# Layer 0: output stores moved from the Activation queue to the SP queue, with SP's step loads issued four steps ahead

A Trainium2 kernel in raw Bass, reviewed for correctness before it was run.

## The reference

~~~python
import numpy as np
import jax
import jax.numpy as jnp
def _softmax(x, axis=-1):
    return jax.nn.softmax(x, axis=axis)
def _gelu(x):
    return jax.nn.gelu(x, approximate=True)
def _silu(x):
    return jax.nn.silu(x)
def _sigmoid(x):
    return jax.nn.sigmoid(x)
def _layernorm(x, axis=-1, eps=1e-5):
    m = jnp.mean(x, axis=axis, keepdims=True)
    v = jnp.var(x, axis=axis, keepdims=True)
    return (x - m) / jnp.sqrt(v + eps)
def _scatter_add(tgt, idx, src, axis=0):
    return tgt.at[idx].add(src)
def _segment_sum(src, seg, n):
    return jax.ops.segment_sum(src, seg, n)
kernel_name = 'mk_conv_preact_d2_conv_nchw512_d85425'
def setup_inputs(seed: int = 0):
    np.random.seed(seed)
    _w = jnp.asarray
    def _rec_inputs():
        import jax
        import jax.numpy as jnp
        _gk = jax.random.key(seed)
        x = -0.000125 + 0.9999 * jax.random.normal(jax.random.fold_in(_gk, 1), (16, 512, 64, 64), jnp.float32)
        return x
    x = _rec_inputs()
    def _L0_conv_setup():
        import jax, jax.numpy as jnp
        import numpy as np
        B, C, H, W, K = (16, 512, 64, 64, 7)
        LN_EPS = 1e-05
        key = jax.random.key(seed)
        ks = jax.random.split(key, 6)
        x = jax.random.normal(ks[0], (B, C, H, W), dtype=jnp.float32)
        K_w = jax.random.normal(ks[1], (K * K, C), dtype=jnp.float32) * 0.02
        K_b = jnp.zeros((K * K,), dtype=jnp.float32)
        conv0_w = jax.random.normal(ks[2], (C, C), dtype=jnp.float32) * 0.02
        conv0_b = jnp.zeros((C,), dtype=jnp.float32)
        ln_w = jnp.ones((C, K, K), dtype=jnp.float32)
        ln_b = jnp.zeros((C, K, K), dtype=jnp.float32)
        conv1_w = jax.random.normal(ks[3], (C, C), dtype=jnp.float32) * 0.02
        conv1_b = jnp.zeros((C,), dtype=jnp.float32)
        return {'x': x, 'K_w': K_w, 'K_b': K_b, 'conv0_w': conv0_w, 'conv0_b': conv0_b, 'ln_w': ln_w, 'ln_b': ln_b, 'conv1_w': conv1_w, 'conv1_b': conv1_b}
    _L0_conv_all = _L0_conv_setup()
    _L0_conv_in = {k: v for k, v in _L0_conv_all.items() if k in ('K_w', 'K_b', 'conv0_w', 'conv0_b', 'ln_w', 'ln_b', 'conv1_w', 'conv1_b', )}
    del _L0_conv_all
    def _L1_conv_setup():
        import jax, jax.numpy as jnp
        import numpy as np
        IN_CH = OUT_CH = M1 = M2 = 64
        B, S1, S2 = (16, 512, 64)
        key = jax.random.key(seed)
        kx, k1, k2 = jax.random.split(key, 3)
        scale = 1.0 / (IN_CH * OUT_CH)
        x = jax.random.normal(kx, (B, S1, S2, M2), dtype=jnp.float32)
        weights1 = scale * jax.random.normal(k1, (IN_CH, OUT_CH, M1, M2), dtype=jnp.float32)
        weights2 = scale * jax.random.normal(k2, (IN_CH, OUT_CH, M1, M2), dtype=jnp.float32)
        return {'x': x, 'weights1': weights1, 'weights2': weights2}
    _L1_conv_all = _L1_conv_setup()
    _L1_conv_in = {k: v for k, v in _L1_conv_all.items() if k in ('weights1', 'weights2', )}
    del _L1_conv_all
    return {
        "x": x,
        "L0_conv_K_w": _L0_conv_in["K_w"],
        "L0_conv_K_b": _L0_conv_in["K_b"],
        "L0_conv_conv0_w": _L0_conv_in["conv0_w"],
        "L0_conv_conv0_b": _L0_conv_in["conv0_b"],
        "L0_conv_ln_w": _L0_conv_in["ln_w"],
        "L0_conv_ln_b": _L0_conv_in["ln_b"],
        "L0_conv_conv1_w": _L0_conv_in["conv1_w"],
        "L0_conv_conv1_b": _L0_conv_in["conv1_b"],
        "L1_conv_weights1": _L1_conv_in["weights1"],
        "L1_conv_weights2": _L1_conv_in["weights2"],
    }
def reference(x, L0_conv_K_w, L0_conv_K_b, L0_conv_conv0_w, L0_conv_conv0_b, L0_conv_ln_w, L0_conv_ln_b, L0_conv_conv1_w, L0_conv_conv1_b, L1_conv_weights1, L1_conv_weights2):
    import jax
    import jax.numpy as jnp
    def _L0_conv_ref(x, K_w, K_b, conv0_w, conv0_b, ln_w, ln_b, conv1_w, conv1_b):
        import jax, jax.numpy as jnp
        import numpy as np
        B, C, H, W, K = (16, 512, 64, 64, 7)
        LN_EPS = 1e-05
        b, c, h, w = x.shape
        kk = K_w.shape[0]
        k = int(round(kk ** 0.5))
        hw = h * w
        query = x.reshape(b, c, hw)
        key = jnp.einsum('bchw,oc->bohw', x, K_w) + K_b[None, :, None, None]
        key = key.reshape(b, kk, hw).transpose(0, 2, 1)
        key = jax.nn.softmax(key, axis=1)
        filters = jnp.einsum('bcn,bnk->bck', query, key).reshape(b, c, k, k)
        filters = jnp.einsum('bcij,oc->boij', filters, conv0_w) + conv0_b[None, :, None, None]
        mean = jnp.mean(filters, axis=(1, 2, 3), keepdims=True)
        var = jnp.var(filters, axis=(1, 2, 3), keepdims=True)
        filters = (filters - mean) * jax.lax.rsqrt(var + LN_EPS)
        filters = filters * ln_w[None] + ln_b[None]
        filters = jax.nn.relu(filters)
        filters = jnp.einsum('bcij,oc->boij', filters, conv1_w) + conv1_b[None, :, None, None]
        wgt = filters.reshape(b * c, 1, k, k)
        x_r = x.reshape(1, b * c, h, w)
        pad = k // 2
        out = jax.lax.conv_general_dilated(x_r, wgt, window_strides=(1, 1), padding=[(pad, pad), (pad, pad)], feature_group_count=b * c, dimension_numbers=('NCHW', 'OIHW', 'NCHW'))
        return out.reshape(b, c, h, w)
    def _L1_conv_ref(x, weights1, weights2):
        import jax, jax.numpy as jnp
        import numpy as np
        IN_CH = OUT_CH = M1 = M2 = 64
        B, S1, S2 = (16, 512, 64)
        in_ch, out_ch, m1, m2 = weights1.shape
        b, s1 = (x.shape[0], x.shape[1])
        x_ft = jnp.fft.fft2(x.astype(jnp.complex64))
        w1 = weights1.astype(jnp.complex64)
        w2 = weights2.astype(jnp.complex64)
        out1 = jnp.einsum('bixy,ioxy->boxy', x_ft[:, :m1, :m2, :], w1)
        out2 = jnp.einsum('bixy,ioxy->boxy', x_ft[:, -m1:, :m2, :], w2)
        pad = jnp.zeros((b, s1 - 2 * m1, m2, out_ch), dtype=jnp.complex64)
        out_ft = jnp.concatenate([out1, pad, out2], axis=1)
        return jnp.real(jnp.fft.ifft2(out_ft)).astype(jnp.float32)
    def _gn(v, G=32, eps=1e-5):
        B_, C_, H_, W_ = v.shape
        g = v.reshape(B_, G, C_ // G, H_, W_)
        m = jnp.mean(g, axis=(2, 3, 4), keepdims=True)
        s = jnp.var(g, axis=(2, 3, 4), keepdims=True)
        return ((g - m) / jnp.sqrt(s + eps)).reshape(v.shape)
    def _ln_c(v, eps=1e-6):
        m = jnp.mean(v, axis=1, keepdims=True)
        s = jnp.var(v, axis=1, keepdims=True)
        return (v - m) / jnp.sqrt(s + eps)
    def _ln_t(v, eps=1e-5):
        m = jnp.mean(v, axis=-1, keepdims=True)
        s = jnp.var(v, axis=-1, keepdims=True)
        return (v - m) / jnp.sqrt(s + eps)
    def _to_tokens(v):
        B_, C_, H_, W_ = v.shape
        return v.reshape(B_, C_, H_ * W_).transpose(0, 2, 1)
    def _from_tokens(t, like):
        B_, C_, H_, W_ = like.shape
        return t.transpose(0, 2, 1).reshape(B_, C_, H_, W_)
    x = x + _L0_conv_ref(_gn(x), L0_conv_K_w, L0_conv_K_b, L0_conv_conv0_w, L0_conv_conv0_b, L0_conv_ln_w, L0_conv_ln_b, L0_conv_conv1_w, L0_conv_conv1_b)
    x = x + _L1_conv_ref(_gn(x), L1_conv_weights1, L1_conv_weights2)
    return x
_drawn_inputs = setup_inputs
def setup_inputs(seed=0):
    import zlib
    import numpy as np
    out = dict(_drawn_inputs(seed))
    spreads = {'L0_conv_K_b': (0.0, 2.0),
     'L0_conv_conv0_b': (0.0, 0.1),
     'L0_conv_ln_w': (1.0, 0.2),
     'L0_conv_ln_b': (0.0, 0.1),
     'L0_conv_conv1_b': (0.0, 0.1)}
    factors = {'L1_conv_weights1': 200.0, 'L1_conv_weights2': 200.0}
    for name, (base, spread) in spreads.items():
        noise = np.random.default_rng([zlib.crc32(name.encode()), seed]).standard_normal(out[name].shape)
        drawn = base * np.exp(spread * noise) if base else spread * noise
        out[name] = jnp.asarray(drawn.astype(out[name].dtype))
    for name, factor in factors.items():
        out[name] = (out[name] * factor).astype(out[name].dtype)
    return out
~~~

## The kernel before

This version passed the check below.

Parts that the change does not touch are left out, as marked.

~~~python
import numpy as np
from contextlib import ExitStack
import concourse.bass as bass
from concourse import mybir
from concourse.alu_op_type import AluOpType as ALU
F32 = mybir.dt.float32
ACT = mybir.ActivationFunctionType
AX = mybir.AxisListType
P = 128
B, C, H, W = 16, 512, 64, 64
HW = H * W
K = 7
TAPS = K * K
PAD = K // 2
T = C // P
GN_EPS = 1e-5
LN_EPS = 1e-5
GN_CH = 16
EROWS = 8
KBLK = H // EROWS + 1
WP = W + 2 * PAD
ERUN = KBLK * WP
XCH = EROWS * ERUN
COPIES = 4
LOADED = 2
QCH = P // (COPIES * EROWS)
QUADS = P // (QCH * EROWS)
SLOTS = QCH * QUADS
G = C // SLOTS
JQ = 2
BAND = 3 * EROWS - 1
BROW = COPIES * BAND * JQ
WIN = 2 * EROWS * JQ
XR = 4
WR = 4
GH = G // 2
TK = 64
HALF = HW // 2
NB = 512
PE_AT = {0: ["mean"], 1: ["var"], 3: ["logit_bias", "logits0"], 4: ["logits1", "logits2"],
         5: ["logits3"], 6: ["peer_max"], 8: ["total"],
         18: ["taps"], 19: ["conv0"], 20: ["ln_mean"], 21: ["ln_var"], 23: ["conv1"], 24: ["bias_fold"]}
for _n in range(9):
    PE_AT.setdefault(9 + _n, [])[:0] = ([f"gather{2 * _n}"] + ([f"gather{2 * _n + 1}"] if _n < 8 else []))
DVE_AT = {0: ["group_mean"], 1: ["group_var"], 2: ["group_rstd"], 3: ["logit_bias", "logits0"],
          4: ["logits1", "logits2"], 5: ["logits3", "logit_max"], 6: ["peer_max"],
          17: ["normalise"], 18: ["taps"], 19: ["conv0"], 20: ["ln_mean"], 21: ["ln_var"], 22: ["ln_relu"],
          23: ["conv1"]}
for _n in range(8):
    DVE_AT[9 + _n] = ["total"] * (_n == 0) + [f"turned{2 * _n}", f"turned{2 * _n + 1}"]
STATS_AT = 24
XP_AT = {1 + 2 * u: u for u in range(2 * T)}
EXP_AT = 7
ROOT_AT, LN_ROOT_AT = 1, 21
BORDER_AT = {4 + 2 * u: u for u in range(2 * T)}
IMAGE_AT = 18
BAND_AT = 25
BANDS_IN = 28
AHEAD = 2
EXPAND_AHEAD = 3
ETURN_AT = [9, 11, 13, 15]
def layer0(nc, x_in, y_out, xpad, band, kw_t, k_b, c0_t, c0_b, c1_t, c1_b, ln_w, ln_b, consts, batches):
    with ExitStack() as ctx:
        def sb(name, shape):
            return ctx.enter_context(nc.sbuf_tensor(name, shape, F32))
        def sem(name):
            return ctx.enter_context(nc.semaphore(name))
        xt = sb("xt", [P, T, HW])
        xp = sb("xp", [P, EROWS, KBLK, WP])
        z = sb("z", [P, HALF])
        e_t = sb("e_t", [P, 2, NB])
        x_t = sb("x_t", [P, 2, C])
        kw = sb("kw", [P, T, TK])
        kws = sb("kws", [P, T, TK])
        kb2 = sb("kb2", [P, 1])
        c0 = sb("c0", [P, T, C])
        c1 = sb("c1", [P, T, C])
        c0b = sb("c0b", [P, T])
        c1b = sb("c1b", [P, T])
        lnw = sb("lnw", [P, T, TAPS])
        lnb = sb("lnb", [P, T, TAPS])
        ident = sb("ident", [P, P])
        group_avg = sb("group_avg", [P, P])
        all_avg = sb("all_avg", [P, P])
        peer = sb("peer", [P, P])
        both = sb("both", [P, P])
        fold = sb("fold", [P, TAPS])
        slot_sel = sb("slot_sel", [P, T, P])
        step_mask = sb("step_mask", [P, G])
        stats = sb("stats", [P, T, HW // NB, 6])
        mv = sb("mv", [P, T, 2])
        mean = sb("mean", [P, T])
        dev = sb("dev", [P, T])
        var = sb("var", [P, T])
        root = sb("root", [P, T])
        rstd = sb("rstd", [P, T])
        newt = sb("newt", [P, T])
        zbias = sb("zbias", [P, 1])
        zmax = sb("zmax", [P, 1])
        nzmax = sb("nzmax", [P, 1])
        esum = sb("esum", [P, 1])
        rsum = sb("rsum", [P, 1])
        taps_n = sb("taps_n", [P, C])
        fil = sb("fil", [P, T, TAPS])
        fil0 = sb("fil0", [P, T, TAPS])
        fstat = sb("fstat", [P, 6])
        fmv = sb("fmv", [P, 2])
        ln_s = sb("ln_s", [P, 6])
        fsum = sb("fsum", [P, T])
        fmask = sb("fmask", [P, T, G])
        bandw = sb("bandw", [P, T, COPIES, BAND, JQ])
        cbias = sb("cbias", [P, G])
        xs = sb("xs", [P, XR, QUADS, ERUN])
        bands = sb("bands", [P, G * QUADS, WIN])
        ws = sb("ws", [P, WR, QUADS, 2, QCH, WIN // 2])
        ch_mask = sb("ch_mask", [P, QCH])
        stage = sb("stage", [P, 2, 2, NB])
        def bank(name):
            return ctx.enter_context(nc.psum_tensor(name, [P, NB], F32))
        conv_ps = [bank("conv_ps0"), bank("conv_ps1")]
        turn_ps = [bank("turn_ps0"), bank("turn_ps1")]
        eturn_ps = bank("eturn_ps")
        taps_ps = bank("taps_ps")
        small_ps = bank("small_ps")
        bias_ps = bank("bias_ps")
        mean_ps, var_ps = small_ps[:, 0:T], small_ps[:, T:2 * T]
        zb_ps, peer_ps, tot_ps = small_ps[:, 8:9], small_ps[:, 10:11], small_ps[:, 12:13]
        lnm_ps, lnv_ps = small_ps[:, 14:15], small_ps[:, 16:17]
        fil_ps = small_ps[:, 32:32 + T * TAPS].rearrange("p (t k) -> p t k", t=T)
        fil2_ps = small_ps[:, 256:256 + T * TAPS].rearrange("p (t k) -> p t k", t=T)
        consts_in = sem("consts_in")
        x_in_s = [sem(f"x_loaded{t}") for t in range(T)]
        x_padded = sem("x_padded")
        pads_set = sem("pads_set")
        xp_stored = [sem("xp_stored0"), sem("xp_stored1")]
        band_stored = sem("band_stored")
        bands_in = [sem("bands_in0"), sem("bands_in1")]
        expanded = sem("expanded")
        xs_in = [sem(f"xs_in{i}") for i in range(XR)]
        xs_clear = sem("xs_clear")
        shifted = sem("shifted")
        step_done = sem("step_done")
        evacuated = sem("evacuated")
        stored = [sem("stored0"), sem("stored1")]
        passed = sem("passed")
        pool_passed = sem("pool_passed")
        sp_passed = sem("sp_passed")
        dve_step = sem("dve_step")
        act_root = sem("act_root")
        act_exp = sem("act_exp")
        act_eturn = sem("act_eturn")
        s_stat = sem("s_stat")
        s_dev = sem("s_dev")
        s_var = sem("s_var")
        s_kws = sem("s_kws")
        s_z = sem("s_z")
        s_zmax = sem("s_zmax")
        s_nzmax = sem("s_nzmax")
        s_rsum = sem("s_rsum")
        s_xt = sem("s_xt")
        s_tapsn = sem("s_tapsn")
        s_fil = sem("s_fil")
        s_fmv = sem("s_fmv")
        s_lndev = sem("s_lndev")
        s_lnvar = sem("s_lnvar")
        s_relu = sem("s_relu")
        s_fmask = sem("s_fmask")
        s_band = sem("s_band")
        cbias_set = sem("cbias_set")
        pe_step = {n: sem("pe_" + n) for n in ("mean", "var", "zbias", "logits", "peer", "total", "eturn",
                                                "xturn", "taps", "fold", "conv0", "lnm", "lnv", "conv1", "cbias")}
        NCONST = 16 * 17
        RIMS = 7
        block = ctx.enter_context(nc.Block())
        def over_batches(eng, body, peeled=1):
            body(None)
            if batches > peeled:
                with eng.Fori(0, batches - peeled) as b:
                    body(b)
            for b in range(max(batches - peeled, 0), batches):
                body(b)
        def plan(b):
            if b is None:
                return False, 0
            if isinstance(b, int) and b == batches - 1:
                return True, None
            return True, b + 1
        @block.sync
        def _(sp):
            for dst, src in ((kw, kw_t), (kb2, k_b), (c0, c0_t), (c1, c1_t), (c0b, c0_b), (c1b, c1_b),
                             (lnw, ln_w), (lnb, ln_b), (ident, consts["ident"]), (group_avg, consts["group_avg"]),
                             (all_avg, consts["all_avg"]), (peer, consts["peer"]), (both, consts["both"]),
                             (fold, consts["fold"]), (slot_sel, consts["slot_sel"]), (step_mask, consts["step_mask"]),
                             (ch_mask, consts["ch_mask"])):
                sp.dma_start(dst[:], src).then_inc(consts_in, 16)
            sp.wait_ge(xs_clear, 1)
            def load_bands(b, h):
                if not (isinstance(b, int) and b == 0):
                    sp.wait_ge(expanded, b * (2 * G) - 2 * G + 2 * GH * (h + 1) + 2)
                    sp.sem_inc(sp_passed, 1)
                sp.wait_ge(band_stored, b * (16 * T) + 16 * T)
                sp.sem_inc(sp_passed, 1)
                for j in range(COPIES):
                    for ch in range(QCH):
                        off = (GH * h * SLOTS + ch) * BROW + j * BAND * JQ
                        row = band[b, off:off + WIN]
                        src = bass.AP(row.tensor, row.offset, [[JQ, EROWS], [QCH * BROW, GH * QUADS], [1, WIN]])
                        p0 = (j * QCH + ch) * EROWS
                        sp.dma_start(bands[p0:p0 + EROWS, GH * QUADS * h:GH * QUADS * (h + 1), :], src
                                     ).then_inc(bands_in[h], 16)
            def load_step(b, g):
                sp.wait_ge(step_done, b * G + g + 1)
                img = xpad[b, g * SLOTS * XCH:(g + 1) * SLOTS * XCH].rearrange("(q p w) -> p q w", q=QUADS, w=ERUN)
                for j in range(LOADED):
                    sp.dma_start(xs[32 * j:32 * j + 32, g % XR, :, 0:ERUN - j], img[:, :, j:ERUN]).then_inc(xs_in[g % XR], 16)
            def batch(b, last):
                for half in range(2):
                    sp.wait_ge(xp_stored[half], b * (16 * T) + 16 * T)
                for g in range(G):
                    load_step(b, g)
                    if g == XR - 1:
                        load_bands(b, 1)
                    if g == BANDS_IN and not last:
                        load_bands(b + 1, 0)
            load_bands(0, 0)
            with sp.Fori(0, batches - 1) as b:
                batch(b, False)
            batch(batches - 1, True)
        @block.gpsimd
        def _(pool):
            nc.gpsimd.memset(xs[:], 0.0).then_inc(xs_clear, 1)
            nc.gpsimd.memset(bandw[:], 0.0).then_inc(xs_clear, 1)
            def load_image(b, u):
                t, part = u // 2, slice(HALF * (u % 2), HALF * (u % 2) + HALF)
                pool.dma_start(xt[:, t, part], x_in[b, t * P:(t + 1) * P].rearrange("c h w -> c (h w)")[:, part]
                               ).then_inc(x_in_s[t], 16)
            def expand(b, g):
                if g % GH == 0:
                    pool.wait_ge(bands_in[g // GH], b * (16 * COPIES * QCH) + 16 * COPIES * QCH)
                pool.wait_ge(step_done, b * G + g + 1 + XR - WR)
                for s in range(2):
                    lo = (1 - s) * EROWS * JQ
                    win = bands[:, QUADS * g:QUADS * (g + 1), lo:lo + WIN // 2]
                    nc.gpsimd.tensor_tensor(ws[:, g % WR, :, s], win.unsqueeze(2).broadcast_to([P, QUADS, QCH, WIN // 2]),
                                            ch_mask[:].unsqueeze(1).unsqueeze(3).broadcast_to([P, QUADS, QCH, WIN // 2]),
                                            ALU.mult).then_inc(expanded, 1)
            def border(b, u):
                t, half = divmod(u, 2)
                pool.wait_ge(s_kws, b + 1)
                if u >= 2:
                    pool.wait_ge(xp_stored[half], b * (16 * T) + 16 * t)
                    pool.sem_inc(pool_passed, 1)
                lo = 4 * half
                rims = [xp[:, lo:lo + 4, :, 0:PAD], xp[:, lo:lo + 4, :, WP - PAD:WP]]
                if half == 0:
                    rims += [xp[:, 0:4, KBLK - 1, PAD:WP - PAD]]
                else:
                    rims += [xp[:, EROWS - PAD:EROWS, 0, PAD:WP - PAD], xp[:, 4:EROWS - PAD, KBLK - 1, PAD:WP - PAD]]
                for rim in rims:
                    nc.gpsimd.tensor_scalar(rim, rim, 0.0, mean[:, t:t + 1], ALU.mult, ALU.add).then_inc(pads_set, 1)
                pool.wait_ge(x_padded, b * (2 * T) + u + 1)
                pool.wait_ge(pads_set, b * (RIMS * T) + RIMS * t + (RIMS if half else 3) + 1)
                dst = xpad[b].rearrange("(g s h w) -> h s g w", g=G, s=SLOTS, h=2)[half, 4 * t:4 * t + 4]
                pool.dma_start(dst, xp[:, lo:lo + 4].rearrange("p e k w -> p (e k w)")).then_inc(xp_stored[half], 16)
            def prep_at(b, g):
                if g in BORDER_AT:
                    border(b, BORDER_AT[g])
                if IMAGE_AT <= g < IMAGE_AT + 2 * T and not (isinstance(b, int) and b == batches - 1):
                    if g == IMAGE_AT:
                        pool.wait_ge(pe_step["xturn"], 32 * b + 32)
                        pool.wait_ge(x_padded, b * (2 * T) + 2 * T)
                    load_image(b + 1, g - IMAGE_AT)
                if g == BAND_AT:
                    pool.wait_ge(s_band, b + 1)
                    for t in range(T):
                        dst = band[b].rearrange("(g s w) -> s g w", g=G, s=SLOTS)[4 * t:4 * t + 4]
                        pool.dma_start(dst, bandw[:, t].rearrange("p j u q -> p (j u q)")).then_inc(band_stored, 16)
            def body(b):
                conv, a = plan(b)
                for g in range(G):
                    if conv and g + EXPAND_AHEAD < G:
                        expand(b, g + EXPAND_AHEAD)
                    elif a is not None and g + EXPAND_AHEAD >= G:
                        expand(a, g + EXPAND_AHEAD - G)
                    if a is not None:
                        prep_at(a, g)
            pool.sem_inc(expanded, 2)
            nc.gpsimd.memset(xp[:], 0.0).then_inc(pads_set, 1)
            pool.wait_ge(pads_set, 1)
            for u in range(2 * T):
                load_image(0, u)
            over_batches(pool, body, peeled=2)
        @block.scalar
        def _(act):
            act.wait_ge(consts_in, NCONST)
            act.sem_inc(evacuated, 2)
            for s in range(2):
                act.sem_inc(stored[s], 16)
            def pad_copy(b, u):
                t, half = divmod(u, 2)
                act.wait_ge(x_in_s[t], b * 32 + 32)
                if u >= 2 or not (isinstance(b, int) and b == 0):
                    act.wait_ge(xp_stored[half], b * (16 * T) + 16 * t)
                src = xt[:, t, :].rearrange("p (k h w) -> p h k w", h=EROWS, w=W)
                for lo, hi, k in ((0, 4, 0),) if half == 0 else ((4, EROWS - PAD, 0), (EROWS - PAD, EROWS, 1)):
                    rows = src[:, 0:EROWS - PAD] if k == 0 else src[:, EROWS - PAD:EROWS]
                    rows = rows[:, ::-1][:, lo - (EROWS - PAD) * k:hi - (EROWS - PAD) * k]
                    ins = nc.scalar.copy(xp[:, lo:hi, k:k + KBLK - 1, PAD:PAD + W], rows)
                ins.then_inc(x_padded, 1)
            def evacuate(b, g):
                s = (g // 2) % 2
                act.wait_ge(step_done, b * G + g + 1 + XR)
                if g == 0:
                    act.wait_ge(pe_step["cbias"], b + 1)
                    nc.scalar.copy(cbias[:], bias_ps[:, 0:G]).then_inc(cbias_set, 1)
                    act.wait_ge(cbias_set, b + 1)
                if g % 2 == 0:
                    act.wait_ge(stored[s], b * (16 * EROWS * G // 4) + 16 * EROWS * (g // 4) + 16)
                nc.scalar.activation(stage[:, s, g % 2, :], conv_ps[g % 2][:], ACT.Identity,
                                     bias=cbias[:, g:g + 1]).then_inc(evacuated, 1)
                if g % 2:
                    act.wait_ge(evacuated, b * G + g + 1 + 2)
                    img = y_out[b].rearrange("(s g) (k e) w -> e s g k w", g=G, e=EROWS)
                    for e in range(EROWS):
                        act.dma_start(img[e, :, g - 1:g + 1], stage[e::EROWS, s].rearrange("p g (k w) -> p g k w", w=W)
                                      ).then_inc(stored[s], 16)
            def prep_at(b, g):
                if g in XP_AT:
                    pad_copy(b, XP_AT[g])
                if g == ROOT_AT:
                    act.wait_ge(s_var, b + 1)
                    nc.scalar.activation(root[:], var[:], ACT.Sqrt).then_inc(act_root, 1)
                if g == EXP_AT:
                    act.wait_ge(s_nzmax, b + 1)
                    nc.scalar.activation(z[:], z[:], ACT.Exp, bias=nzmax[:, 0:1], accum_out=esum[:, 0:1]).then_inc(act_exp, 1)
                if g in ETURN_AT:
                    r = ETURN_AT.index(g)
                    act.wait_ge(pe_step["eturn"], 4 * b + r + 1)
                    if r >= 2:
                        act.wait_ge(pe_step["taps"], b * 16 + 4 * (r - 1))
                    nc.scalar.copy(e_t[:, r % 2, :], eturn_ps[:]).then_inc(act_eturn, 1)
                if g == LN_ROOT_AT:
                    act.wait_ge(s_lnvar, b + 1)
                    nc.scalar.activation(ln_s[:, 3:4], ln_s[:, 2:3], ACT.Sqrt).then_inc(act_root, 1)
            def body(b):
                conv, a = plan(b)
                for g in range(G):
                    if conv:
                        evacuate(b, g)
                    if a is not None:
                        prep_at(a, g)
            over_batches(act, body)
            for s in range(2):
                act.wait_ge(stored[s], batches * 16 * EROWS * G // 4 + 16)
        @block.vector
        def _(dve):
            dve.wait_ge(consts_in, NCONST)
            dve.wait_ge(xs_clear, 2)
            v = nc.vector
            n = [0]
            base = [0]
            def done(ins):
                ins.then_inc(dve_step, 1)
                n[0] += 1
            def settle():
                dve.wait_ge(dve_step, base[0] + n[0])
            def shift(b, g):
                half = LOADED * QCH * EROWS
                dve.wait_ge(xs_in[g % XR], b * (16 * LOADED * G // XR) + 16 * LOADED * (g // XR + 1))
                v.tensor_copy(xs[half:2 * half, g % XR, :, 0:ERUN - LOADED], xs[0:half, g % XR, :, LOADED:ERUN]
                              ).then_inc(shifted, 1)
            def stats_of(b, i):
                t, k = divmod(i, HW // NB)
                if k == 0:
                    dve.wait_ge(x_in_s[t], b * 32 + 32)
                done(v.bn_stats(stats[:, t, k, :], xt[:, t, k * NB:(k + 1) * NB]))
            def stats_end(b):
                settle()
                dve.sem_inc(passed, 1)
                for t in range(T):
                    done(v.bn_aggr(mv[:, t, :], stats[:, t].rearrange("p i s -> p (i s)")))
                settle()
                dve.sem_inc(s_stat, 1)
            def group_mean(b):
                dve.wait_ge(pe_step["mean"], b + 1)
                dve.wait_ge(pads_set, RIMS * T * b + 1)
                done(v.tensor_copy(mean[:], mean_ps))
                settle()
                done(v.tensor_tensor(dev[:], mv[:, :, 0], mean[:], ALU.subtract))
                settle()
                done(v.tensor_tensor(dev[:], dev[:], dev[:], ALU.mult))
                settle()
                v.tensor_tensor(dev[:], dev[:], mv[:, :, 1], ALU.add).then_inc(s_dev, 1)
            def group_var(b):
                dve.wait_ge(pe_step["var"], b + 1)
                v.tensor_scalar(var[:], var_ps, GN_EPS, None, ALU.add).then_inc(s_var, 1)
            def group_rstd(b):
                dve.wait_ge(act_root, 2 * b + 1)
                done(v.reciprocal(rstd[:], root[:]))
                settle()
                done(v.tensor_tensor(newt[:], rstd[:], rstd[:], ALU.mult))
                dve.wait_ge(s_var, b + 1)
                settle()
                done(v.tensor_tensor(newt[:], newt[:], var[:], ALU.mult))
                settle()
                done(v.tensor_scalar(newt[:], newt[:], -0.5, 1.5, ALU.mult, ALU.add))
                settle()
                done(v.tensor_tensor(rstd[:], rstd[:], newt[:], ALU.mult))
                settle()
                for t in range(T):
                    done(v.tensor_scalar(kws[:, t, :], kw[:, t, :], rstd[:, t:t + 1], None, ALU.mult))
                settle()
                dve.sem_inc(s_kws, 1)
            def logit_bias(b):
                dve.wait_ge(pe_step["zbias"], b + 1)
                done(v.tensor_tensor(zbias[:], kb2[:], zb_ps, ALU.subtract))
                settle()
            def logits(b, i):
                dve.wait_ge(pe_step["logits"], 4 * b + i + 1)
                v.tensor_scalar(z[:, i * NB:(i + 1) * NB], turn_ps[i % 2][:], zbias[:, 0:1], None, ALU.add).then_inc(s_z, 1)
            def logit_max(b):
                dve.wait_ge(s_z, 4 * b + 4)
                v.tensor_reduce(zmax[:], z[:], AX.X, ALU.max).then_inc(s_zmax, 1)
            def peer_max(b):
                dve.wait_ge(pe_step["peer"], b + 1)
                done(v.tensor_tensor(nzmax[:], zmax[:], peer_ps, ALU.max))
                settle()
                v.tensor_scalar(nzmax[:], nzmax[:], -1.0, None, ALU.mult).then_inc(s_nzmax, 1)
            def total(b):
                dve.wait_ge(pe_step["total"], b + 1)
                v.reciprocal(rsum[:], tot_ps).then_inc(s_rsum, 1)
# ... lines 432 to 488 left out
            def conv1(b):
# ... lines 490 to 500 left out
                for j in range(K):
                    done(v.tensor_copy(bandw[:, :, j % COPIES, EROWS + 1:EROWS + 1 + K, j // COPIES], rows[:, :, :, j]))
                settle()
                dve.sem_inc(s_band, 1)
# ... lines 505 to 520 left out
            def body(b):
# ... lines 522 to 524 left out
                else:
                    more = not (isinstance(a, int) and a == batches - 1)
                    n[0], base[0] = 0, a * DVE_STEPS + chunks + T
                for g in range(G):
                    if conv and g + AHEAD < G:
                        shift(b, g + AHEAD)
                    elif a is not None and g + AHEAD >= G:
                        shift(a, g + AHEAD - G)
                    if a is not None:
                        for name in DVE_AT.get(g, ()):
                            pieces[name](a)
# ... lines 536 to 547 left out
        def _(pe):
            mm = nc.tensor.matmul
            pe.wait_ge(consts_in, NCONST)
            pe.sem_inc(step_done, XR)
            def conv_step(b, g, s):
                if s == 0:
                    pe.wait_ge(shifted, b * G + g + 1)
                    pe.wait_ge(expanded, b * (2 * G) + 2 * g + 2 + 2)
                    pe.wait_ge(evacuated, b * G + g + 1)
                out = conv_ps[g % 2]
                for jq in range(JQ):
                    for q in range(QUADS):
                        lhs = ws[:, g % WR, q, s].rearrange("p c (e q) -> p (c e) q", q=JQ)[:, :, jq]
                        rhs = xs[:, g % XR, q, :].rearrange("p (k w) -> p k w", w=WP)[
                            :, s:s + KBLK - 1, COPIES * jq:COPIES * jq + W]
                        ins = mm(out[32 * q:32 * q + 32, :], lhs, rhs, start=s == 0 and jq == 0, stop=s == 1 and jq == JQ - 1)
# ... lines 564 to 593 left out
            def gather(b, i):
# ... lines 595 to 600 left out
                if i < 16:
                    for h in range(2):
                        if i:
                            pe.wait_ge(s_xt, 32 * b + 2 * (i - 1) + h + 1)
                        elif h == 0:
                            pe.wait_ge(s_z, 4 * b + 4)
                        for t in range(T):
# ... lines 608 to 639 left out
            def bias_fold(b):
                pe.wait_ge(s_fmask, b + 1)
                if not (isinstance(b, int) and b == 0):
                    pe.wait_ge(cbias_set, b)
                for t in range(T):
# ... lines 645 to 654 left out
            def body(b):
                conv, a = plan(b)
                for g in range(G):
                    work = PE_AT.get(g, ()) if a is not None else ()
                    if conv:
                        conv_step(b, g, 0)
# ... lines 661 to 667 left out
DVE_STEPS = 84
def layer0_constants():
# ... lines 670 to 677 left out
    for t in range(T):
        slot_sel[:, t, :] = (4 * t + i[:, None] // G == i[None] // EROWS)
    step_mask = (i[:, None] % G == np.arange(G)[None]).astype(f)
    ident = np.eye(P, dtype=f)
    ch_mask = (i[:, None] // EROWS % QCH == np.arange(QCH)[None]).astype(f)
    return {"ch_mask": ch_mask, "ident": ident, "group_avg": group_avg, "all_avg": np.full((P, P), 1 / P, f), "peer": peer,
            "both": ident + peer, "fold": fold, "slot_sel": slot_sel, "step_mask": step_mask}
# ... lines 685 to 696 left out
FCH = 64
HALFK = H // 2 + 1
SGRP = FCH // GN_CH
RI = 2
SPEC = W * RI
KQ = 16
def forward(nc, y_out, spec, consts, batches):
    with ExitStack() as ctx:
        def sb(name, shape):
            return ctx.enter_context(nc.sbuf_tensor(name, shape, F32))
        def sem(name):
            return ctx.enter_context(nc.semaphore(name))
        img = sb("img", [P, 2, FCH, W])
        zh = sb("zh", [P, 2, 2, FCH, HALFK])
        xh = sb("xh", [P, 2, HALFK, SPEC])
# ... lines 712 to 722 left out
        h_ps = [ctx.enter_context(nc.psum_tensor(f"h_ps{i}", [P, NB], F32)) for i in range(2)]
        w_ps = [ctx.enter_context(nc.psum_tensor(f"w_ps{i}", [P, NB], F32)) for i in range(2)]
        s_ps = ctx.enter_context(nc.psum_tensor("s_ps", [P, NB], F32))
# ... lines 726 to 738 left out
        NH = FCH // 4
        NW = HALFK // 3
        STEPS = 20
# ... lines 742 to 747 left out
        def _(sp):
            for dst, src in ((half_avg, consts["half_avg"]), (fh, consts["fh"]), (fw, consts["fw"])):
                sp.dma_start(dst[:], src).then_inc(consts_in, 16)
            def body(b, k, b0):
                sp.wait_ge(img_used, b + 1)
                for blk in range(2):
                    lo = blk * (C - FCH)
                    sp.dma_start(img[FCH * blk:FCH * (blk + 1), k], y_out[b, lo:lo + FCH].rearrange("c h w -> h c w")
                                 ).then_inc(img_in[k], 16)
            pairs(sp, body)
# ... lines 758 to 766 left out
        def _(dve):
            v = nc.vector
            counts = []
            def body(b, k, b0):
# ... lines 771 to 776 left out
                dve.wait_ge(img_in[k], b0 * 16 + 32)
                flat = img[:, k].rearrange("p c w -> p (c w)")
                size = GN_CH * W
                for g in range(SGRP):
# ... lines 781 to 841 left out
        def _(pe):
# ... lines 843 to 845 left out
            def body(b, k, b0):
# ... lines 847 to 851 left out
                for i in range(NH):
                    pe.wait_ge(zh_done, b * NH + i + 1)
                    for c in range(4):
                        for r in range(RI):
                            ins = mm(h_ps[i % 2][FCH * r:FCH * r + FCH, 2 * HALFK * c:2 * HALFK * (c + 1)],
                                     img[:, k, 4 * i + c, :], fh[:, r, :], start=True, stop=True)
                    ins.then_inc(h_done, 1)
                pe.wait_ge(h_done, b * NH + NH)
# ... lines 860 to 869 left out
def mix(nc, w1, w2, spec, mixed, cols, consts, batches):
    with ExitStack() as ctx:
        def sb(name, shape):
            return ctx.enter_context(nc.sbuf_tensor(name, shape, F32))
        def sem(name):
            return ctx.enter_context(nc.semaphore(name))
# ... lines 876 to 884 left out
        m_ps = [ctx.enter_context(nc.psum_tensor(f"m_ps{i}", [P, NB], F32)) for i in range(2)]
        c_ps = [ctx.enter_context(nc.psum_tensor(f"c_ps{i}", [P, NB], F32)) for i in range(2)]
# ... lines 887 to 895 left out
        y_copied = sem("y_copied")
        y_out = sem("y_out")
        yt_in = sem("yt_in")
        passed = sem("m_passed")
# ... lines 900 to 902 left out
        NC = batches * P // NB
        RB = RI * batches
# ... lines 905 to 911 left out
        def _(sp):
# ... lines 913 to 929 left out
            with sp.Fori(0, HALFK // 4 - 1) as i:
                for j in range(4):
# ... lines 932 to 936 left out
                    load_spec(kx + 1, j % 2)
                    sp.wait_ge(y_out, kx * 128)
                    sp.sem_inc(passed, 1)
                    sp.wait_ge(c_done, kx * NC)
                    load_mixed(kx - 1)
            for kx in range(HALFK - 4, HALFK + 1):
# ... lines 943 to 945 left out
                if kx + 1 < HALFK:
                    sp.wait_ge(turned, kx)
                    load_spec(kx + 1, (kx + 1) % 2)
                sp.wait_ge(y_out, kx * 128)
                sp.sem_inc(passed, 1)
                sp.wait_ge(c_done, kx * NC)
                load_mixed(kx - 1)
        @block.vector
        def _(dve):
# ... lines 955 to 957 left out
            def body(kx, par, ring, first):
                a_row, b_row = (0, 1) if first else (1, 0)
                a, bb = rows_a[:, ring], rows_b[:, ring]
                if isinstance(kx, int):
                    dve.wait_ge(w0_in, 32)
                    bb, b_row = a, 0
                elif first:
                    dve.wait_ge(w_in[ring], 16 * (kx - 1 - 2 * ring) + 64)
                a = a[:, :, W * a_row:W * (a_row + 1)]
# ... lines 967 to 984 left out
        def _(act):
# ... lines 986 to 991 left out
            def mix_out(kx):
                for i in range(4):
                    act.wait_ge(mixed_done, 4 * kx + i + 1 + 4)
                    if i == 0:
                        act.wait_ge(y_out, kx * 128)
                    nc.scalar.copy(yk[:, 4 * i:4 * i + 4].rearrange("p s c -> p (s c)"), m_ps[i % 2][:]
                                   ).then_inc(y_copied, 1)
                act.wait_ge(y_copied, 4 * kx + 4 + 2)
                dst = mixed[kx].rearrange("(s q r) b c -> q r b s c", q=4, r=RI)
                for q in range(4):
                    for r in range(RI):
                        p0 = q * 32 + r * batches
                        act.dma_start(dst[q, r], yk[p0:p0 + batches]).then_inc(y_out, 16)
            def inverse_out(kx):
                for i in range(NC):
# ... lines 1007 to 1061 left out
def backward(nc, y_out, cols, consts, batches):
    with ExitStack() as ctx:
        def sb(name, shape):
            return ctx.enter_context(nc.sbuf_tensor(name, shape, F32))
        def sem(name):
            return ctx.enter_context(nc.semaphore(name))
# ... lines 1068 to 1070 left out
        ps = [ctx.enter_context(nc.psum_tensor(f"d_ps{i}", [P, NB], F32)) for i in range(4)]
# ... lines 1072 to 1077 left out
        ND = W // 2 // 4
# ... lines 1079 to 1084 left out
        def _(sp):
# ... lines 1086 to 1088 left out
            def body(b, k, b0):
# ... lines 1090 to 1095 left out
                for blk in range(2):
                    lo = blk * (C - FCH)
                    sp.dma_start(xb[FCH * blk:FCH * (blk + 1), k], y_out[b, lo:lo + FCH].rearrange("c h w -> c (h w)")
                                 ).then_inc(xb_in[k], 16)
            pairs(sp, body)
# ... lines 1101 to 1112 left out
        def _(dve):
            dve.sem_inc(added, 4 + 2 * ND)
            def body(b, k, b0):
                dve.wait_ge(xb_in[k], b0 * 16 + 32)
                img = xb[:, k].rearrange("p (h w) -> p w h", w=W)
                for i in range(ND):
                    dve.wait_ge(d_done, b * ND + i + 1)
                    cols_ = img[:, 8 * i:8 * i + 8, :]
                    nc.vector.tensor_tensor(cols_, ps[i % 4][:].rearrange("p (w h) -> p w h", w=8), cols_, ALU.add).then_inc(added, 1)
            pairs(dve, body)
        @block.scalar
        def _(act):
            def body(b, k, b0):
                act.wait_ge(added, b * ND + ND + 4 + 2 * ND)
                for blk in range(2):
                    lo = blk * (C - FCH)
                    act.dma_start(y_out[b, lo:lo + FCH].rearrange("c h w -> c (h w)"), xb[FCH * blk:FCH * (blk + 1), k]
                                  ).then_inc(outs[k], 16)
            pairs(act, body)
            for k in range(2):
                act.wait_ge(outs[k], 16 * batches + 16)
def layer1_constants():
# ... lines 1135 to 1154 left out
    gh[0, :, 0], gh[1, :, 1] = rows, rows
    half = np.zeros((P, P))
    half[:FCH, :FCH] = half[FCH:, FCH:] = 1 / FCH
    return {"half_avg": half.astype(f), "fh": fh.reshape(P, RI, 2 * HALFK).astype(f), "fw": fw.reshape(P, SPEC).astype(f),
            "gw": gw.reshape(P, P).astype(f), "gh": gh.reshape(P, P).astype(f)}
def build(nc, ap, out, consts):
    def scratch(name, shape):
        return nc.dram_tensor(name, shape, F32).ap()
# ... lines 1163 to 1170 left out
_OUT = ((B, C, H, W), "float32")
def kernel(x, L0_conv_K_w, L0_conv_K_b, L0_conv_conv0_w, L0_conv_conv0_b, L0_conv_ln_w, L0_conv_ln_b,
# ... lines 1173 to 1183 left out
    ap = {n[3:]: nc.dram_tensor(n, a.shape, F32, kind="ExternalInput").ap() for n, a in arrays.items()}
    out = nc.dram_tensor("out", _OUT[0], F32, kind="ExternalOutput").ap()
# ... lines 1186 to 1189 left out
~~~

## The change

The Activation engine should only evacuate PSUM and prepare the next batch, without spending time issuing eight output DMAs for every two steps. SP takes over the stores: it waits on `evacuated`, sends the staged pair to `y_out` and raises `stored`. So that a store never delays a load the convolution needs, SP now runs `XR` steps ahead. It loads step g+4 when step g ends and starts the next batch's first four steps within the current batch. The two band loads move to fit the new order.

~~~diff
--- before.py
+++ after.py
@@ -54,9 +54,9 @@
 ROOT_AT, LN_ROOT_AT = 1, 21
 BORDER_AT = {4 + 2 * u: u for u in range(2 * T)}
 IMAGE_AT = 18
 BAND_AT = 25
-BANDS_IN = 28
+BANDS_IN = 27
 AHEAD = 2
 EXPAND_AHEAD = 3
 ETURN_AT = [9, 11, 13, 15]
 def layer0(nc, x_in, y_out, xpad, band, kw_t, k_b, c0_t, c0_b, c1_t, c1_b, ln_w, ln_b, consts, batches):
@@ -212,18 +212,36 @@
                 sp.wait_ge(step_done, b * G + g + 1)
                 img = xpad[b, g * SLOTS * XCH:(g + 1) * SLOTS * XCH].rearrange("(q p w) -> p q w", q=QUADS, w=ERUN)
                 for j in range(LOADED):
                     sp.dma_start(xs[32 * j:32 * j + 32, g % XR, :, 0:ERUN - j], img[:, :, j:ERUN]).then_inc(xs_in[g % XR], 16)
+            def store_steps(b, g):
+                sp.wait_ge(evacuated, b * G + g + 1 + 2)
+                sp.sem_inc(sp_passed, 1)
+                s = (g // 2) % 2
+                img = y_out[b].rearrange("(s g) (k e) w -> e s g k w", g=G, e=EROWS)
+                for e in range(EROWS):
+                    sp.dma_start(img[e, :, g - 1:g + 1], stage[e::EROWS, s].rearrange("p g (k w) -> p g k w", w=W)
+                                 ).then_inc(stored[s], 16)
+            def first_steps(b, g):
+                if g == 0:
+                    for half in range(2):
+                        sp.wait_ge(xp_stored[half], b * (16 * T) + 16 * T)
+                load_step(b, g)
             def batch(b, last):
-                for half in range(2):
-                    sp.wait_ge(xp_stored[half], b * (16 * T) + 16 * T)
                 for g in range(G):
-                    load_step(b, g)
-                    if g == XR - 1:
+                    if g + XR < G:
+                        load_step(b, g + XR)
+                    elif not last:
+                        first_steps(b + 1, g + XR - G)
+                    if g == 2:
                         load_bands(b, 1)
                     if g == BANDS_IN and not last:
                         load_bands(b + 1, 0)
+                    if g % 2:
+                        store_steps(b, g)
             load_bands(0, 0)
+            for g in range(XR):
+                first_steps(0, g)
             with sp.Fori(0, batches - 1) as b:
                 batch(b, False)
             batch(batches - 1, True)
         @block.gpsimd
@@ -317,14 +335,8 @@
                 if g % 2 == 0:
                     act.wait_ge(stored[s], b * (16 * EROWS * G // 4) + 16 * EROWS * (g // 4) + 16)
                 nc.scalar.activation(stage[:, s, g % 2, :], conv_ps[g % 2][:], ACT.Identity,
                                      bias=cbias[:, g:g + 1]).then_inc(evacuated, 1)
-                if g % 2:
-                    act.wait_ge(evacuated, b * G + g + 1 + 2)
-                    img = y_out[b].rearrange("(s g) (k e) w -> e s g k w", g=G, e=EROWS)
-                    for e in range(EROWS):
-                        act.dma_start(img[e, :, g - 1:g + 1], stage[e::EROWS, s].rearrange("p g (k w) -> p g k w", w=W)
-                                      ).then_inc(stored[s], 16)
             def prep_at(b, g):
                 if g in XP_AT:
                     pad_copy(b, XP_AT[g])
                 if g == ROOT_AT:
~~~

## The check

The check is the build for the chip, then a run in the instruction-level simulator with its race detector on. The run must end, and the outputs must be finite and agree with the reference within bounds. The ways it can end:

A. it passes
B. a data race: two accesses to the same memory (SBUF, PSUM or DRAM) that nothing orders, a PSUM bank conflict among them
C. a semaphore race: a wait that different increments can meet, or an increment or clear that is not ordered with a wait and can change what the wait sees
D. deadlock or hang: instructions wait on each other for ever, whether the build finds the cycle, the simulator stops, or the run times out
E. NaN or inf turns up in an output or on the way
F. wrong values: finite, but they differ from the reference by more than the check allows
G. a read of memory that was never written or still holds another tile's data, or an access out of bounds
H. the build refuses the kernel: no space, an operand or instruction that the hardware rules do not allow, or a check of the builder such as low-precision accumulation
I. the chip stops the program with an error

## The review, before the run

**`stage` (Activation writes, SP DMA reads).** SP waits `evacuated >= b*G + g + 1 + 2`. Two initial increments plus b·32+g+1 activations give exactly that value, so both halves of the pair are written. The next even evacuation on the same `s` waits `stored[s] >= b*1024 + 128*(g//4) + 16`. For g=4 this is 144: the initial 16 plus the eight DMAs of the g=1 store. At most one store per `s` is in flight, so no other increments can meet the wait. Safe.

**End of layer.** Odd g from 1 to 31 gives eight stores per `s` per batch, 1024 increments. Activation's final wait, `batches * 16 * EROWS * G // 4 + 16`, still covers all of them.

**`xs` ring.** `load_step(b, g + XR)` waits `step_done >= b*32+g+5`. With PE's initial 4, that means step g, the previous user of the slot, is finished. For g=28..31, `first_steps(b + 1, g - 28)` waits for steps 28..31 in the same way. Steps 0..3 of batch 0 are loaded before the loop. Every step is loaded once, in the old order, so the `xs_in` counts in `shift` hold.

**`xpad`.** `first_steps` waits for both halves of `xp_stored` at (b+1)·64+64 before step 0 of the new batch. Pool issues those stores by its step 18 and SP asks at 28. Later loads follow in program order. The last batch skips these loads, so b+1 never exceeds 15.

**`bands`.** The load of half 1 at g=2 waits for `expanded >= 64b+2`, all of the previous batch. Pool first needs it when it reaches `expand(b, 16)` at its step 13. The load of half 0 at g=27 waits for 64b+34, the first 16 expansions of batch b. Pool needs it at step 29.

**Deadlock.** While SP waits for evacuation g, loads through g+4 are already issued. PE step g+2 needs evacuation g anyway, so the new wait adds no tighter limit.

At g=27, `load_bands(b + 1, 0)` precedes store 27 and waits for `band_stored`, which Pool raises after its step 25. That depends on conv1 at PE and DVE step 23 and, through Pool's `expand`, on PE step 24, which needs evacuation 22 and hence only stores through 19. Loads through 31 are out by then. Evacuation 30 is the first to need store 27, and nothing behind `band_stored` needs evacuation 30. No cycle.

**Least trusted place: `cbias`.** The deleted `act.wait_ge(evacuated, ...)` also made Activation wait for its own activation at g=31. `nc.scalar.copy(cbias[:], bias_ps[:, 0:G])` at (b, 0) now overwrites `cbias` with no semaphore proving that activation (b-1, 31) has finished reading it.

PE step (b, 0) waits `evacuated >= 32b+1`, which proves only evacuation 30. `pe_step["cbias"]` dates from PE step 24. SP observes evacuation 31 only after loading step 3, and the `stored` wait comes after the copy.

What remains is program order on one engine, a read followed by a later write. The PSUM page calls ScalarE's queue strict FIFO. `pad_copy` already relies on in-order completion, since only its last copy raises `x_padded`. The hazard documented for back-to-back instructions is read after write, and `act.wait_ge(cbias_set, b + 1)` still guards that one. If the detector demands a semaphore even for a same-engine write after read, this is where it fires.

**Other items.** DMA access patterns and dtypes are those Activation used before. `sp_passed` is never waited on in the code shown. The arithmetic is unchanged, so numerics are too. Symbolic `b + 1` addressing was already used for `band`.

Chances: A 63%, B 23%, C 4%, D 5%, E 0.5%, F 1%, G 1%, H 2%, I 0.5%.

Forecast: A

## The result

The version failed with a data race.

~~~text
RaceCondition: Single-core race (core 0)
WRITE(cbias) without proper synchronization with prior op READ(cbias) which is Activation instruction #71, but this WRITE is only synchronized with Activation instructions through #70.
Prior Instruction I-2725 : ACT Activation wait:S[step_done]>=R[Activation_tmp_2722] out=[dt.float32@stage_set+1536:[[2048, 128], [1, 512]]] in=[dt.float32@conv_ps1_set:[[512, 128], [1, 512]], dt.float32@cbias_set+31:[[32, 128], [1, 1]], 1, 0] func=ActivationFunctionType.Identity  update:S[evacuated]++1
Current Instruction I-2491 : ACT TensorCopy wait:S[pe_cbias]>=R[Activation_tmp_2488] out=[dt.float32@cbias_set:[[32, 128], [1, 32]]] in=[dt.float32@bias_ps_set:[[512, 128], [1, 32]]]  update:S[cbias_set]++1
~~~

## The repair

A later version passed the same check. Against the failing version:

~~~diff
--- before.py
+++ after.py
@@ -324,18 +324,19 @@
                     rows = src[:, 0:EROWS - PAD] if k == 0 else src[:, EROWS - PAD:EROWS]
                     rows = rows[:, ::-1][:, lo - (EROWS - PAD) * k:hi - (EROWS - PAD) * k]
                     ins = nc.scalar.copy(xp[:, lo:hi, k:k + KBLK - 1, PAD:PAD + W], rows)
                 ins.then_inc(x_padded, 1)
             def evacuate(b, g):
                 s = (g // 2) % 2
                 act.wait_ge(step_done, b * G + g + 1 + XR)
                 if g == 0:
                     act.wait_ge(pe_step["cbias"], b + 1)
+                    act.wait_ge(evacuated, b * G + 2)
                     nc.scalar.copy(cbias[:], bias_ps[:, 0:G]).then_inc(cbias_set, 1)
                     act.wait_ge(cbias_set, b + 1)
                 if g % 2 == 0:
                     act.wait_ge(stored[s], b * (16 * EROWS * G // 4) + 16 * EROWS * (g // 4) + 16)
                 nc.scalar.activation(stage[:, s, g % 2, :], conv_ps[g % 2][:], ACT.Identity,
                                      bias=cbias[:, g:g + 1]).then_inc(evacuated, 1)
             def prep_at(b, g):
                 if g in XP_AT:
                     pad_copy(b, XP_AT[g])
~~~

## Why

The race is between two Activation instructions. `nc.scalar.activation(..., bias=cbias[:, g:g + 1])` at g=31 reads the last column of `cbias`. The next batch's `nc.scalar.copy(cbias[:], bias_ps[:, 0:G])` at g=0 overwrites the whole tile.

The operands identify the read. `cbias_set+31` is column g=31. `stage_set+1536` is s=1 with g%2=1, and (31//2)%2 = 1.

The instruction numbers fit the first conv trip. Preparing one batch takes 19 Activation instructions: 12 copies in `pad_copy`, the first root, the exponential, four copies out of `eturn_ps`, and the LayerNorm root. `body(None)` issues those 19. The first trip of the Fori issues one `cbias` copy, 32 evacuations and another 19, which brings the total to 71. Nothing is prepared on this engine after g=21, so #71 is evacuation 31 and #70 is evacuation 30. The write is then the copy at the start of the second trip, b=1. Its instruction number, I-2491, is below that of the read, I-2725, as expected when the pair spans the loop's back edge.

Before that copy the engine waits on two semaphores:

- `act.wait_ge(step_done, b * G + g + 1 + XR)` asks for 37, so PE has finished step (1, 0). PE began that step after `pe.wait_ge(evacuated, b * G + g + 1)`, which asks for 33. Two of those are the initial `act.sem_inc(evacuated, 2)`, so 31 activations are proved, namely evacuations 0 to 30.
- `act.wait_ge(pe_step["cbias"], b + 1)` dates from PE's work at step 24 of the previous conv trip, which is earlier still.

No chain of waits covers evacuation 31. This is the message's "only synchronized with Activation instructions through #70".

In the earlier version Activation issued the output stores itself, after `act.wait_ge(evacuated, b * G + g + 1 + 2)`. At g=31 of the first trip that asked for 34, so the engine waited for its own activation to complete. The line was written for the DMA, but it also closed the `cbias` pair. The change moved the wait to SP's `store_steps` and removed it from Activation. SP's wait does not come back in time: SP loads step (1, 3) before the g=31 store, and PE step (1, 0) needs nothing issued later. The `stored` wait in `evacuate` follows the copy and, at g=0, concerns the other half of `stage`.

The repair adds one line, `act.wait_ge(evacuated, b * G + 2)`, just before the copy. For b=1 it asks for 34, that is, the two initial increments and all 32 evacuations of the previous trip. In the code shown only Activation raises `evacuated`, so nothing there lets the value be reached in another way. For b=0 the initial 2 satisfies it. It waits on instructions already issued by the same engine, so it adds no cycle. It cures the missing order and does not hide it: the write now waits for the read's completion.

The rest of the change stays as it was: the stores on SP, the loads `XR` steps ahead, `first_steps`, the band load at g=2 and `BANDS_IN = 27`. The repaired version passes with all of these, so none of them had to be undone once the order of the `cbias` pair was restored.

The tool does not print the loop trip. That rests on the count above. By the code, later trips have the same gap, but only this one report is printed.

## On a chip

Nothing shown settles whether it does harm: the Trainium skill's "PSUM — Partial Sum Buffer" calls ScalarE's queue strict FIFO, and no page measures a same-engine write after a read. The Trainium skill's "ScalarE: Activation LUTs" does measure back-to-back ACTIVATEs overlapping by about 93 ns, so FIFO alone does not prove that the read is over. If the copy did get ahead of it, step 31 of a batch would be given the next batch's bias.

## The review in hindsight

The review found the exact pair and arithmetic, including that PE's wait "proves only evacuation 30", and then chose A with B at 23%.

The step that went wrong is "What remains is program order on one engine, a read followed by a later write", treated as enough because of FIFO order and because "`pad_copy` already relies on in-order completion". The `pad_copy` precedent is a different claim. There a later instruction's increment vouches, to another engine, for earlier instructions. It does not show that a later instruction may touch the same bytes without any increment being waited on. The two copies in `pad_copy` also write disjoint rows, so they say nothing about a conflict.

The earlier version was no precedent for unsynchronised order either. Its deleted `act.wait_ge(evacuated, b * G + g + 1 + 2)` covered this very pair, so its pass never tested the case. The printed Activation code shows no unguarded same-engine overwrite that had passed. That called for B once the chain was seen to stop at evacuation 30.

The checks on `stage`, `xs`, `xpad`, `bands` and deadlock agree with the repaired run.

## What to carry to other kernels

When a DMA moves to another engine's queue and takes its wait along, list everything that wait ordered on the old engine, including the engine's own earlier instructions. For each tile overwritten once per trip, follow the semaphore chain from the last read of the previous trip to the write. Here a chain that ended one instruction short was reported as a race although both instructions were on the Activation engine. The remedy can be a single wait on a semaphore that the reading instruction already raises.
